# First full version: raw-Bass fused long convolution (kernel generation, Toeplitz matmuls) with an int8-style gated FFN, pipelined over five engines

A Trainium2 kernel in raw Bass, reviewed for correctness before it was run.

## The reference

~~~python
import numpy as np
import jax
import jax.numpy as jnp
def _softmax(x, axis=-1):
    return jax.nn.softmax(x, axis=axis)
def _gelu(x):
    return jax.nn.gelu(x, approximate=True)
def _silu(x):
    return jax.nn.silu(x)
def _sigmoid(x):
    return jax.nn.sigmoid(x)
def _layernorm(x, axis=-1, eps=1e-05):
    m = jnp.mean(x, axis=axis, keepdims=True)
    v = jnp.var(x, axis=axis, keepdims=True)
    return (x - m) / jnp.sqrt(v + eps)
def _scatter_add(tgt, idx, src, axis=0):
    return tgt.at[idx].add(src)
def _segment_sum(src, seg, n):
    return jax.ops.segment_sum(src, seg, n)
kernel_name = 'mk_adaln_ffn_d1_seqx_r2_647b9e'
def setup_inputs(seed: int=0):
    np.random.seed(seed)
    _w = jnp.asarray
    def _rec_inputs():
        import jax
        import jax.numpy as jnp
        _rk = jax.random.key(seed)
        x = -0.0003929 + 0.9999 * jax.random.normal(jax.random.fold_in(_rk, 1), (32, 128, 2048), jnp.float32)
        _lenS = 128 - jax.random.randint(jax.random.fold_in(_rk, 7), (32,), 0, max(1, 128 // 4) + 1, jnp.int32)
        _lenS2 = 128 - jax.random.randint(jax.random.fold_in(_rk, 8), (32,), 0, max(1, 128 // 4) + 1, jnp.int32)
        itok_B_78_3631 = jax.random.randint(jax.random.fold_in(_rk, 11), (32,), 78, 1816, jnp.int32)
        return (x, itok_B_78_3631)
    x, itok_B_78_3631 = _rec_inputs()
    def _L0_cond_setup():
        import math
        import jax, jax.numpy as jnp
        import numpy as np
        B, H, N, L = (16, 128, 64, 2048)
        DT_MIN, DT_MAX = (0.001, 0.1)
        def _get_kernel(log_dt, C, log_A_real, A_imag, length):
            dt = jnp.exp(log_dt)
            Cc = C[..., 0] + 1j * C[..., 1]
            A = -jnp.exp(log_A_real) + 1j * A_imag
            dtA = A * dt[:, None]
            Ct = Cc * (jnp.exp(dtA) - 1.0) / A
            P = dtA[:, :, None] * jnp.arange(length, dtype=jnp.float32)
            K = 2.0 * jnp.einsum('hn,hnl->hl', Ct, jnp.exp(P)).real
            return K
        key = jax.random.key(seed)
        ks = jax.random.split(key, 5)
        u = jax.random.normal(ks[0], (B, H, L), dtype=jnp.float32)
        log_dt = jax.random.uniform(ks[1], (H,), dtype=jnp.float32) * (math.log(DT_MAX) - math.log(DT_MIN)) + math.log(DT_MIN)
        C = jax.random.normal(ks[2], (H, N, 2), dtype=jnp.float32)
        log_A_real = jnp.log(0.5 * jnp.ones((H, N), dtype=jnp.float32))
        A_imag = math.pi * jnp.broadcast_to(jnp.arange(N, dtype=jnp.float32), (H, N))
        D = jax.random.normal(ks[3], (H,), dtype=jnp.float32)
        length = jax.random.randint(ks[4], (B,), 1, L + 1, dtype=jnp.int32)
        return {'u': u, 'log_dt': log_dt, 'C': C, 'log_A_real': log_A_real, 'A_imag': A_imag, 'D': D, 'length': length}
    _L0_cond_all = _L0_cond_setup()
    _L0_cond_in = {k: v for k, v in _L0_cond_all.items() if k in ('log_dt', 'C', 'log_A_real', 'A_imag', 'D')}
    del _L0_cond_all
    def _L0_ffn_setup():
        import jax, jax.numpy as jnp
        import numpy as np
        H = 2048
        I = 1024
        SWIGLU_LIMIT = 10.0
        QMAX = 127.0
        def _quantize_weight(w):
            s = jnp.maximum(jnp.max(jnp.abs(w), axis=1) / QMAX, 1e-08)
            q = jnp.clip(jnp.round(w / s[:, None]), -QMAX, QMAX)
            return (q.astype(jnp.float32), s.astype(jnp.float32))
        def _dynamic_quant(x, inv_smooth):
            xs = x.astype(jnp.float32) * inv_smooth
            scale = jnp.maximum(jnp.max(jnp.abs(xs), axis=-1, keepdims=True) / QMAX, 1e-08)
            q = jnp.clip(jnp.round(xs / scale), -QMAX, QMAX)
            return (q, scale)
        def _quant_gemm(q, x_scale, w_q, w_scale):
            acc = q @ w_q.T
            return acc * x_scale * w_scale[None, :]
        key = jax.random.key(seed)
        ks = jax.random.split(key, 4)
        x = jax.random.normal(ks[0], (2, 2048, H), dtype=jnp.float32)
        w_gate, s_wgate = _quantize_weight(jax.random.normal(ks[1], (I, H)) * 0.02)
        w_up, s_wup = _quantize_weight(jax.random.normal(ks[2], (I, H)) * 0.02)
        w_down, s_wdown = _quantize_weight(jax.random.normal(ks[3], (H, I)) * 0.02)
        inv_gate = jnp.ones((H,), jnp.float32)
        inv_up = jnp.ones((H,), jnp.float32)
        inv_inter = jnp.ones((I,), jnp.float32)
        return {'x': x, 'w_gate': w_gate, 's_wgate': s_wgate, 'w_up': w_up, 's_wup': s_wup, 'w_down': w_down, 's_wdown': s_wdown, 'inv_gate': inv_gate, 'inv_up': inv_up, 'inv_inter': inv_inter}
    _L0_ffn_all = _L0_ffn_setup()
    _L0_ffn_in = {k: v for k, v in _L0_ffn_all.items() if k in ('w_gate', 's_wgate', 'w_up', 's_wup', 'w_down', 's_wdown', 'inv_gate', 'inv_up', 'inv_inter')}
    del _L0_ffn_all
    return {'x': x, 'itok_B_78_3631': itok_B_78_3631, 'L0_cond_log_dt': _L0_cond_in['log_dt'], 'L0_cond_C': _L0_cond_in['C'], 'L0_cond_log_A_real': _L0_cond_in['log_A_real'], 'L0_cond_A_imag': _L0_cond_in['A_imag'], 'L0_cond_D': _L0_cond_in['D'], 'L0_ffn_w_gate': _L0_ffn_in['w_gate'], 'L0_ffn_s_wgate': _L0_ffn_in['s_wgate'], 'L0_ffn_w_up': _L0_ffn_in['w_up'], 'L0_ffn_s_wup': _L0_ffn_in['s_wup'], 'L0_ffn_w_down': _L0_ffn_in['w_down'], 'L0_ffn_s_wdown': _L0_ffn_in['s_wdown'], 'L0_ffn_inv_gate': _L0_ffn_in['inv_gate'], 'L0_ffn_inv_up': _L0_ffn_in['inv_up'], 'L0_ffn_inv_inter': _L0_ffn_in['inv_inter']}
def reference(x, itok_B_78_3631, L0_cond_log_dt, L0_cond_C, L0_cond_log_A_real, L0_cond_A_imag, L0_cond_D, L0_ffn_w_gate, L0_ffn_s_wgate, L0_ffn_w_up, L0_ffn_s_wup, L0_ffn_w_down, L0_ffn_s_wdown, L0_ffn_inv_gate, L0_ffn_inv_up, L0_ffn_inv_inter):
    import jax
    import jax.numpy as jnp
    def _L0_cond_ref(u, log_dt, C, log_A_real, A_imag, D, length):
        import math
        import jax, jax.numpy as jnp
        import numpy as np
        B, H, N, L = (16, 128, 64, 2048)
        DT_MIN, DT_MAX = (0.001, 0.1)
        def _get_kernel(log_dt, C, log_A_real, A_imag, length):
            dt = jnp.exp(log_dt)
            Cc = C[..., 0] + 1j * C[..., 1]
            A = -jnp.exp(log_A_real) + 1j * A_imag
            dtA = A * dt[:, None]
            Ct = Cc * (jnp.exp(dtA) - 1.0) / A
            P = dtA[:, :, None] * jnp.arange(length, dtype=jnp.float32)
            K = 2.0 * jnp.einsum('hn,hnl->hl', Ct, jnp.exp(P)).real
            return K
        Bq, Hq, Lq = u.shape
        K = _get_kernel(log_dt, C, log_A_real, A_imag, Lq)
        n = 2 * Lq
        kf = jnp.fft.rfft(K, n=n)
        uf = jnp.fft.rfft(u, n=n)
        y = jnp.fft.irfft(uf * kf[None], n=n)[..., :Lq]
        y = y + u * D[:, None]
        mask = (jnp.arange(Lq)[None, :] < length[:, None]).astype(u.dtype)
        return y * mask[:, None, :]
    def _L0_ffn_ref(x, w_gate, s_wgate, w_up, s_wup, w_down, s_wdown, inv_gate, inv_up, inv_inter):
        import jax, jax.numpy as jnp
        import numpy as np
        H = 2048
        I = 1024
        SWIGLU_LIMIT = 10.0
        QMAX = 127.0
        def _quantize_weight(w):
            s = jnp.maximum(jnp.max(jnp.abs(w), axis=1) / QMAX, 1e-08)
            q = jnp.clip(jnp.round(w / s[:, None]), -QMAX, QMAX)
            return (q.astype(jnp.float32), s.astype(jnp.float32))
        def _dynamic_quant(x, inv_smooth):
            xs = x.astype(jnp.float32) * inv_smooth
            scale = jnp.maximum(jnp.max(jnp.abs(xs), axis=-1, keepdims=True) / QMAX, 1e-08)
            q = jnp.clip(jnp.round(xs / scale), -QMAX, QMAX)
            return (q, scale)
        def _quant_gemm(q, x_scale, w_q, w_scale):
            acc = q @ w_q.T
            return acc * x_scale * w_scale[None, :]
        orig_shape = x.shape
        x_flat = x.reshape(-1, H).astype(jnp.bfloat16)
        qg, sg = _dynamic_quant(x_flat, inv_gate)
        qu, su = _dynamic_quant(x_flat, inv_up)
        gate_out = _quant_gemm(qg, sg, w_gate, s_wgate)
        up_out = _quant_gemm(qu, su, w_up, s_wup)
        inter = jax.nn.silu(gate_out) * up_out
        inter = jnp.clip(inter, -SWIGLU_LIMIT, SWIGLU_LIMIT).astype(jnp.bfloat16)
        qi, si = _dynamic_quant(inter, inv_inter)
        out = _quant_gemm(qi, si, w_down, s_wdown)
        return out.reshape(orig_shape)
    x = x + _L0_ffn_ref(_L0_cond_ref(x, L0_cond_log_dt, L0_cond_C, L0_cond_log_A_real, L0_cond_A_imag, L0_cond_D, itok_B_78_3631), L0_ffn_w_gate, L0_ffn_s_wgate, L0_ffn_w_up, L0_ffn_s_wup, L0_ffn_w_down, L0_ffn_s_wdown, L0_ffn_inv_gate, L0_ffn_inv_up, L0_ffn_inv_inter)
    return x
_drawn_inputs = setup_inputs
def setup_inputs(seed=0):
    import zlib
    import numpy as np
    out = dict(_drawn_inputs(seed))
    spreads = {'L0_cond_log_A_real': (-0.6931471824645996, 0.2),
     'L0_ffn_inv_gate': (1.0, 0.2),
     'L0_ffn_inv_up': (1.0, 0.2),
     'L0_ffn_inv_inter': (1.0, 0.2)}
    factors = {}
    for name, (base, spread) in spreads.items():
        noise = np.random.default_rng([zlib.crc32(name.encode()), seed]).standard_normal(out[name].shape)
        drawn = base * np.exp(spread * noise) if base else spread * noise
        out[name] = jnp.asarray(drawn.astype(out[name].dtype))
    for name, factor in factors.items():
        out[name] = (out[name] * factor).astype(out[name].dtype)
    return out
~~~

## The kernel

A first version; none has passed the check yet.

The kernel builds the SSM convolution kernel on chip from powers of z held in two tables. It stores that kernel as an fp16 high/low pair in DRAM and applies it to each channel as Toeplitz matmuls. Every four channels form one 128-token tile, which is masked, transposed, quantised, sent through the gate, up and down matmuls and added to x. A three-stage software pipeline (conv of group i, gate/up of i-1, down of i-2) runs under hand-written semaphores, and set-up scratch is laid over the main-loop buffers to fit SBUF.

~~~python
import math
import concourse.bass as bass
from concourse import mybir
from contextlib import ExitStack
F32 = mybir.dt.float32
BF16 = mybir.dt.bfloat16
F16 = mybir.dt.float16
I32 = mybir.dt.int32
ALU = mybir.AluOpType
ACT = mybir.ActivationFunctionType
AX = mybir.AxisListType
B, H, L = 32, 128, 2048
INNER = 1024
P = 128
NB = L // P
CPG = P // B
GROUPS = H // CPG
COLS = NB * B
MODES = 64
KIN = INNER // P
QMAX = 127.0
ROUND = 1.5 * 2.0 ** 23
KSCALE = 128.0
LIMIT = 10.0
PAD = P
KROW = PAD + L
NC_E, NC_F = 64, 32
LOG_E, LOG_F = 6, 5
NPOW = LOG_E + LOG_F
KBATCH = 8
NKB = H // KBATCH
ITEMS = 2 * NPOW + 2
ROUNDS = -(-(ITEMS + 1) // 4)
TWO_PI = 2.0 * math.pi
C1 = 6.28125
C2 = 0.0019350051879882812
C3 = TWO_PI - C1 - C2
LN2_HI = 0.693359375
LN2_LO = math.log(2.0) - LN2_HI
def program(nc, x_tok, x_conv, lens, log_dt, c_ri, log_ar, a_im, d_row, w_gate, s_gate, w_up, s_up,
            w_down, s_down, inv_gate, inv_up, inv_inter, out):
    ctx = ExitStack()
    with ctx:
        def sb(name, shape, dt):
            return ctx.enter_context(nc.sbuf_tensor(name, shape, dt))
        def ps(name, shape, dt):
            return ctx.enter_context(nc.psum_tensor(name, shape, dt))
        def sem(name):
            return ctx.enter_context(nc.semaphore(name))
        kpad = nc.dram_tensor("kpad", (H, 2, KROW), F16, kind="Internal")
        wg = sb("wg", [P, NB, INNER], BF16)
        wu = sb("wu", [P, NB, INNER], BF16)
        wd = sb("wd", [P, KIN, L], BF16)
        inv_gu = sb("inv_gu", [P, 2, L], F32)
        inv_i = sb("inv_i", [P, INNER], F32)
        sw_g = sb("sw_g", [P, INNER], F32)
        sw_u = sb("sw_u", [P, INNER], F32)
        sw_d = sb("sw_d", [P, L], F32)
        mask = sb("mask", [P, COLS], BF16)
        ident = sb("ident", [P, P], BF16)
        toep = sb("toep", [P, 2, 2, L], F16)
        xc = sb("xc", [P, 2, COLS], F32)
        u = sb("u", [P, 2, 2, COLS], F16)
        y = sb("y", [P, NB, CPG, B], BF16)
        xs = sb("xs", [P, 2, L], F32)
        q = sb("q", [P, 2, L], BF16)
        qT = sb("qT", [P, 2, NB, P], BF16)
        qi = sb("qi", [P, INNER], BF16)
        xo = sb("xo", [P, L], F32)
        amax = sb("amax", [P, 2], F32)
        sc = sb("sc", [P, 2], F32)
        rs = sb("rs", [P, 2], F32)
        amax_i = sb("amax_i", [P, 1], F32)
        sc_i = sb("sc_i", [P, 1], F32)
        rs_i = sb("rs_i", [P, 1], F32)
        hgate = xs[:, 0, 0:INNER]
        hup = xs[:, 0, INNER:L]
        hb = xs[:, 1, 0:INNER // 2].bitcast(BF16)
        xsi = xs[:, 1, INNER:L]
        qiT = sb("qiT", [P, KIN, P], BF16)
        e_tab = wd[:, :, :].rearrange("p a b -> p (a b)").bitcast(F32).rearrange(
            "p (r c h) -> p r c h", r=2, c=NC_E)
        f_tab = xs[:, :, :].rearrange("p a b -> p (a b)").rearrange("p (r a h) -> p r a h", r=2, a=NC_F)
        tmp = toep[:, :, :, :].rearrange("p a b c -> p (a b c)").bitcast(F32).rearrange(
            "p (r c h) -> p r c h", r=2, h=MODES)
        zpad = xo[:, 0:(ITEMS + 2) * MODES].rearrange("p (k n) -> p k n", n=MODES)
        zbase = zpad[:, 1:1 + ITEMS, :]
        nz = NPOW * MODES
        qf = q[:, :, :].rearrange("p a b -> p (a b)").bitcast(F32)
        qTf = qT[:, :, :, :].rearrange("p a b c -> p (a b c)").bitcast(F32)
        pw_x, pw_t = qf[:, 0:nz], qf[:, nz:2 * nz]
        pw_n, pw_f = qTf[:, 0:nz], qTf[:, nz:2 * nz]
        zt = qTf[:, 0:24 * MODES].rearrange("p (k h) -> p k h", h=MODES)
        yf = y[:, :, :, :].rearrange("p a b c -> p (a b c)").bitcast(F32)
        pw_q = yf[:, 0:nz]
        xcf = xc[:, :, :].rearrange("p a b -> p (a b)")
        cin = xcf[:, 0:2 * MODES].rearrange("p (n r) -> p n r", r=2)
        ar = xcf[:, 128:192]
        ai = xcf[:, 192:256]
        sm = [xcf[:, 256 + 64 * k:320 + 64 * k] for k in range(10)]
        ea = xcf[:, 900:965]
        identf = toep[:, 0, 0, 0:256].bitcast(F32)
        kst = q[:, :, :].rearrange("p a b -> p (a b)").bitcast(F16).rearrange(
            "p (s g h c) -> p s g h c", s=4, g=2, h=KBATCH)
        iota_t = xs[:, 0, 0:COLS].bitcast(I32)
        len_t = xs[:, 0, COLS:COLS + B].bitcast(I32)
        drow = sb("drow", [1, H], F32)
        zero = sb("zero", [P, 2, PAD], F16)
        halfpi = sb("halfpi", [P, 1], F32)
        conv_ps = ps("conv_ps", [P, 2, COLS], F32)
        tp_ps = ps("tp_ps", [P, 2, 1024], BF16)
        mm_ps = ps("mm_ps", [P, 4, 512], F32)
        mm_bf = mm_ps[:, :, :].rearrange("p a b -> p (a b)").bitcast(BF16).rearrange("p (a b) -> p a b", a=4)
        par_in = sem("par_in")
        drow_in = sem("drow_in")
        tab_in = sem("tab_in")
        len_in = sem("len_in")
        w_in = sem("w_in")
        wd_in = sem("wd_in")
        id_step = sem("id_step")
        iota_set = sem("iota_set")
        zero_set = sem("zero_set")
        zero_out = sem("zero_out")
        prep = sem("prep")
        sin_done = sem("sin_done")
        zb_ready = sem("zb_ready")
        zt_ps = sem("zt_ps")
        zt_sb = sem("zt_sb")
        tabs_ready = sem("tabs_ready")
        k_ps = sem("k_ps")
        k_fixed = sem("k_fixed")
        k_hi = sem("k_hi")
        k_lo = sem("k_lo")
        k_out = [sem(f"k_out{s}") for s in range(4)]
        mask_ready = sem("mask_ready")
        toep_in = [sem(f"toep_in{s}") for s in range(2)]
        xc_in = [sem(f"xc_in{s}") for s in range(2)]
        u_hi = sem("u_hi")
        u_lo = sem("u_lo")
        conv_done = sem("conv_done")
        y_ready = sem("y_ready")
        yT_done = sem("yT_done")
        xs_ready = sem("xs_ready")
        amax_ready = sem("amax_ready")
        sc_ready = sem("sc_ready")
        rs_ready = sem("rs_ready")
        t_ready = sem("t_ready")
        q_ready = sem("q_ready")
        qT_done = sem("qT_done")
        qT_sb = sem("qT_sb")
        gu_done = sem("gu_done")
        g_scaled = sem("g_scaled")
        u_scaled = sem("u_scaled")
        silu_done = sem("silu_done")
        in_step = sem("in_step")
        ti_ready = sem("ti_ready")
        qi_ready = sem("qi_ready")
        qiT_done = sem("qiT_done")
        qiT_sb = sem("qiT_sb")
        dn_done = sem("dn_done")
        o_scaled = sem("o_scaled")
        o_ready = sem("o_ready")
        xo_in = sem("xo_in")
        o_out = sem("o_out")
        kp = kpad.ap() if hasattr(kpad, "ap") else kpad
        block = ctx.enter_context(nc.Block())
        @block.sync
        def _(sp):
            sp.dma_start(ea[:, 0:1], log_dt.rearrange("(h o) -> h o", o=1)).then_inc(par_in, 16)
            sp.dma_start(ea[:, 1:1 + MODES], log_ar).then_inc(par_in, 16)
            sp.dma_start(ai, a_im).then_inc(par_in, 16)
            sp.dma_start(cin, c_ri).then_inc(par_in, 16)
            sp.dma_start(drow[:, :], d_row.rearrange("(o h) -> o h", o=1)).then_inc(drow_in, 16)
            sp.dma_start(len_t, lens.partition_broadcast(P)).then_inc(len_in, 16)
            for row, src in ((inv_gu[:, 0, :], inv_gate), (inv_gu[:, 1, :], inv_up), (inv_i[:, :], inv_inter),
                             (sw_g[:, :], s_gate), (sw_u[:, :], s_up), (sw_d[:, :], s_down)):
                sp.dma_start(row, src.partition_broadcast(P)).then_inc(tab_in, 16)
            sp.wait_ge(zero_set, 1)
            sp.dma_start(kp[:, :, 0:PAD], zero[:, :, :]).then_inc(zero_out, 16)
            for n in range(NKB):
                sp.wait_ge(k_hi, n + 1)
                sp.wait_ge(k_lo, n + 1)
                for g in range(2):
                    dst = kp[n * KBATCH:(n + 1) * KBATCH, g, PAD:KROW].rearrange("h (a c) -> a h c", c=NC_E)
                    sp.dma_start(dst, kst[0:NC_F, n % 4, g, :, :]).then_inc(k_out[n % 4], 16)
            sp.wait_ge(zero_out, 16)
            for s in range(4):
                sp.wait_ge(k_out[s], 32 * (NKB // 4))
            def group(i, g_conv, g_out):
                if g_conv:
                    for c in range(CPG):
                        j = CPG * i + c
                        if not (isinstance(i, int) and j < 2):
                            sp.wait_ge(u_hi, j - 1)
                            sp.wait_ge(u_lo, j - 1)
                        sp.dma_start(xc[:, c % 2, :], x_conv[j, :, :]).then_inc(xc_in[c % 2], 16)
                        if not (isinstance(i, int) and j < 2):
                            sp.wait_ge(conv_done, j - 1)
                        src = bass.AP(kpad, 1 + j * (2 * KROW), [[1, P], [KROW, 2], [1, L]])
                        sp.dma_start(toep[:, c % 2, :, :], src).then_inc(toep_in[c % 2], 16)
                        if g_out and c == 1:
                            if not (isinstance(i, int) and i == 2):
                                sp.wait_ge(o_out, 16 * (i - 2))
                            sp.dma_start(xo[:, :], x_tok[i - 2, :, :]).then_inc(xo_in, 16)
                elif g_out:
                    sp.wait_ge(o_out, 16 * (i - 2))
                    sp.dma_start(xo[:, :], x_tok[i - 2, :, :]).then_inc(xo_in, 16)
                if g_out:
                    sp.wait_ge(o_ready, 4 * (i - 2) + 4)
                    sp.dma_start(out[i - 2, :, :], xo[:, :]).then_inc(o_out, 16)
            group(0, True, False)
            group(1, True, False)
            group(2, True, True)
            with sp.Fori(3, GROUPS) as i:
                group(i, True, True)
            group(GROUPS, False, True)
            group(GROUPS + 1, False, True)
            sp.wait_ge(o_out, 16 * GROUPS)
        @block.gpsimd
        def _(pool):
            pool.memset(identf, 0.0).then_inc(id_step, 1)
            pool.memset(ident[:, :], 0.0).then_inc(id_step, 1)
            pool.memset(zero[:, :, :], 0.0).then_inc(zero_set, 1)
            pool.memset(halfpi[:, :], math.pi / 2).then_inc(id_step, 1)
            pool.wait_ge(id_step, 3)
            for m in (identf, ident[:, :]):
                pool.affine_select(out=m, in_=m, compare_op=ALU.not_equal, fill=1.0, base=0,
                                   pattern=[[-1, P]], channel_multiplier=1).then_inc(id_step, 1)
            pool.iota(iota_t.rearrange("p (i b) -> p i b", b=B), pattern=[[P, NB], [0, B]], base=0,
                      channel_multiplier=1).then_inc(iota_set, 1)
            for k in range(0, NB, 4):
                for w, src in ((wg, w_gate), (wu, w_up)):
                    pool.dma_start(w[:, k:k + 4, :], src[k:k + 4, :, :].rearrange("k p n -> p k n")).then_inc(w_in, 16)
            pool.wait_ge(k_ps, NKB)
            for k in range(0, KIN, 2):
                pool.dma_start(wd[:, k:k + 2, :], w_down[k:k + 2, :, :].rearrange("k p n -> p k n")).then_inc(wd_in, 16)
            def low_parts(i):
                for c in range(CPG):
                    j = CPG * i + c
                    pool.wait_ge(u_hi, j + 1)
                    pool.tensor_tensor(out=u[:, c % 2, 1, :], in0=xc[:, c % 2, :], in1=u[:, c % 2, 0, :],
                                       op=ALU.subtract).then_inc(u_lo, 1)
            with pool.Fori(0, GROUPS) as i:
                low_parts(i)
        @block.scalar
        def _(act):
            act.wait_ge(sin_done, 1)
            act.activation(pw_t, pw_t, ACT.Sin).then_inc(sin_done, 1)
            act.wait_ge(id_step, 5)
            act.activation(pw_f, pw_f, ACT.Sin, scale=-1.0, bias=halfpi[:, 0:1]).then_inc(sin_done, 1)
            for n in range(NKB):
                act.wait_ge(k_fixed, n + 1)
                if n >= 4:
                    act.wait_ge(k_out[n % 4], 32 * (n // 4))
                act.activation(kst[0:NC_F, n % 4, 0, :, :].rearrange("p h c -> p (h c)"),
                               mm_ps[0:NC_F, n % 4, :], ACT.Copy).then_inc(k_hi, 1)
            def high_part(i, c):
                j = CPG * i + c
                s = c % 2
                act.wait_ge(xc_in[s], 16 * ((CPG * i + c - s) // 2 + 1) if isinstance(i, int)
                            else 32 * i + 16 * (c // 2 + 1))
                if not (isinstance(i, int) and j < 2):
                    act.wait_ge(conv_done, j - 1)
                act.activation(u[:, s, 0, :], xc[:, s, :], ACT.Copy).then_inc(u_hi, 1)
            def group(i, g_conv, g_mid, g_out):
                if g_conv:
                    high_part(i, 1)
                if g_out:
                    act.wait_ge(ti_ready, i - 1)
                    if not (isinstance(i, int) and i == 2):
                        act.wait_ge(qiT_done, i - 2)
                    act.activation(qi[:, :], xsi, ACT.Copy, bias=-ROUND).then_inc(qi_ready, 1)
                if g_conv:
                    high_part(i, 2)
                if g_mid:
                    act.wait_ge(t_ready, 2 * i - 1)
                    if not (isinstance(i, int) and i == 1):
                        act.wait_ge(qT_done, 4 * i - 4)
                    act.activation(q[:, 0, :], xs[:, 0, :], ACT.Copy, bias=-ROUND).then_inc(q_ready, 1)
                if g_out:
                    act.wait_ge(qiT_done, i - 1)
                    act.activation(qiT[:, :, :].rearrange("p k t -> p (k t)"), mm_bf[:, 3, :],
                                   ACT.Copy).then_inc(qiT_sb, 1)
                if g_mid:
                    act.wait_ge(t_ready, 2 * i)
                    act.activation(q[:, 1, :], xs[:, 1, :], ACT.Copy, bias=-ROUND).then_inc(q_ready, 1)
                if g_conv:
                    high_part(i, 3)
                if g_mid:
                    for n in range(4):
                        act.wait_ge(qT_done, 4 * (i - 1) + n + 1)
                        if n == 0 and not (isinstance(i, int) and i == 1):
                            act.wait_ge(gu_done, 4 * (i - 1))
                        bank = tp_ps[:, n, :] if n < 2 else mm_bf[:, n - 2, :]
                        act.activation(qT[:, n // 2, 8 * (n % 2):8 * (n % 2) + 8, :].rearrange("p k t -> p (k t)"),
                                       bank, ACT.Copy).then_inc(qT_sb, 1)
                if g_conv and not (isinstance(i, int) and i == GROUPS - 1):
                    high_part(i + 1, 0)
                if g_mid:
                    for n in range(2):
                        act.wait_ge(g_scaled, 2 * (i - 1) + n + 1)
                        half = hgate[:, 512 * n:512 * n + 512]
                        act.activation(half, half, ACT.Silu).then_inc(silu_done, 1)
            high_part(0, 0)
            group(0, True, False, False)
            group(1, True, True, False)
            group(2, True, True, True)
            with act.Fori(3, GROUPS - 1) as i:
                group(i, True, True, True)
            group(GROUPS - 1, True, True, True)
            group(GROUPS, False, True, True)
            group(GROUPS + 1, False, False, True)
        @block.vector
        def _(dve):
            steps = [0]
            def then(ins):
                steps[0] += 1
                ins.then_inc(prep, 1)
                dve.wait_ge(prep, steps[0])
            def exp_of(dst, x, t, n, f, r):
                then(dve.tensor_scalar(x, x, -87.0, 88.0, ALU.max, ALU.min))
                then(dve.tensor_scalar(t, x, 1.0 / math.log(2.0), ROUND, ALU.mult, ALU.add))
                then(dve.tensor_scalar(n, t, -ROUND, None, ALU.add))
                then(dve.scalar_tensor_tensor(out=f, in0=n, scalar=-LN2_HI, in1=x, op0=ALU.mult, op1=ALU.add))
                then(dve.scalar_tensor_tensor(out=f, in0=n, scalar=-LN2_LO, in1=f, op0=ALU.mult, op1=ALU.add))
                then(dve.tensor_scalar(t.bitcast(I32), n, 127.0, None, ALU.add))
                then(dve.tensor_scalar(t.bitcast(I32), t.bitcast(I32), 23, None, ALU.logical_shift_left))
                then(dve.tensor_scalar(r, f, 1.0 / math.factorial(7), None, ALU.mult))
                for k in range(6, 0, -1):
                    then(dve.scalar_tensor_tensor(out=r, in0=r, scalar=1.0 / math.factorial(k), in1=f,
                                                  op0=ALU.add, op1=ALU.mult))
                then(dve.scalar_tensor_tensor(out=dst, in0=r, scalar=1.0, in1=t, op0=ALU.add, op1=ALU.mult))
            dve.wait_ge(par_in, 64)
            n1 = MODES + 1
            exp_of(ea, ea, pw_t[:, 0:n1], pw_n[:, 0:n1], pw_f[:, 0:n1], pw_q[:, 0:n1])
            dt = ea[:, 0:1]
            then(dve.tensor_scalar(ar, ea[:, 1:n1], -1.0, None, ALU.mult))
            px = pw_x.rearrange("p (k n) -> p k n", n=MODES)
            pt = pw_t.rearrange("p (k n) -> p k n", n=MODES)
            then(dve.tensor_scalar(px[:, 0, :], ar, dt, None, ALU.mult))
            for k in range(1, NPOW):
                then(dve.tensor_scalar(px[:, k, :], px[:, 0, :], 2.0 ** k, None, ALU.mult))
            mag = pw_x
            exp_of(mag, pw_x, pw_t, pw_n, pw_f, pw_q)
            then(dve.tensor_scalar(pt[:, 0, :], ai, dt, None, ALU.mult))
            for k in range(1, NPOW):
                then(dve.tensor_scalar(pt[:, k, :], pt[:, 0, :], 2.0 ** k, None, ALU.mult))
            then(dve.tensor_scalar(pw_n, pw_t, 1.0 / TWO_PI, ROUND, ALU.mult, ALU.add))
            then(dve.tensor_scalar(pw_n, pw_n, -ROUND, None, ALU.add))
            for part in (C1, C2, C3):
                then(dve.scalar_tensor_tensor(out=pw_t, in0=pw_n, scalar=-part, in1=pw_t, op0=ALU.mult, op1=ALU.add))
            then(dve.tensor_scalar(pw_t, pw_t, -3.1415925, 3.1415925, ALU.max, ALU.min))
            then(dve.scalar_tensor_tensor(out=pw_f, in0=pw_t, scalar=-1.0, in1=pw_t, op0=ALU.mult, op1=ALU.max))
            dve.engine_nop().then_inc(sin_done, 1) if False else dve.tensor_copy(sm[9], ar).then_inc(sin_done, 1)
            dve.wait_ge(sin_done, 3)
            zb = zbase.rearrange("p (k r) n -> p k r n", r=2)
            dve.memset(zpad[:, 0, :], 0.0)
            dve.memset(zpad[:, ITEMS + 1, :], 0.0)
            mk, sk, ck = (v.rearrange("p (k n) -> p k n", n=MODES) for v in (mag, pw_t, pw_f))
            then(dve.tensor_tensor(out=zb[:, 0:NPOW, 0, :], in0=mk, in1=ck, op=ALU.mult))
            then(dve.scalar_tensor_tensor(out=zb[:, 0:LOG_E, 1, :], in0=mk[:, 0:LOG_E, :], scalar=-1.0,
                                          in1=sk[:, 0:LOG_E, :], op0=ALU.mult, op1=ALU.mult))
            then(dve.tensor_tensor(out=zb[:, LOG_E:NPOW, 1, :], in0=mk[:, LOG_E:NPOW, :],
                                   in1=sk[:, LOG_E:NPOW, :], op=ALU.mult))
            zr0, zc0 = zb[:, 0, 0, :], zb[:, 0, 1, :]
            c0, c1 = cin[:, :, 0], cin[:, :, 1]
            wr, nr, ni, den, t0, t1 = sm[0], sm[1], sm[2], sm[3], sm[4], sm[5]
            then(dve.tensor_scalar(wr, zr0, -1.0, None, ALU.add))
            then(dve.tensor_tensor(out=nr, in0=c0, in1=wr, op=ALU.mult))
            then(dve.tensor_tensor(out=t0, in0=c1, in1=zc0, op=ALU.mult))
            then(dve.tensor_tensor(out=nr, in0=nr, in1=t0, op=ALU.add))
            then(dve.tensor_tensor(out=ni, in0=c1, in1=wr, op=ALU.mult))
            then(dve.tensor_tensor(out=t0, in0=c0, in1=zc0, op=ALU.mult))
            then(dve.tensor_tensor(out=ni, in0=ni, in1=t0, op=ALU.subtract))
            then(dve.tensor_tensor(out=den, in0=ar, in1=ar, op=ALU.mult))
            then(dve.tensor_tensor(out=t0, in0=ai, in1=ai, op=ALU.mult))
            then(dve.tensor_tensor(out=den, in0=den, in1=t0, op=ALU.add))
            then(dve.reciprocal(den, den))
            then(dve.tensor_tensor(out=t0, in0=nr, in1=ar, op=ALU.mult))
            then(dve.tensor_tensor(out=t1, in0=ni, in1=ai, op=ALU.mult))
            then(dve.tensor_tensor(out=t0, in0=t0, in1=t1, op=ALU.add))
            then(dve.scalar_tensor_tensor(out=zb[:, NPOW, 0, :], in0=t0, scalar=2.0 * KSCALE, in1=den,
                                          op0=ALU.mult, op1=ALU.mult))
            then(dve.tensor_tensor(out=t0, in0=ni, in1=ar, op=ALU.mult))
            then(dve.tensor_tensor(out=t1, in0=nr, in1=ai, op=ALU.mult))
            then(dve.tensor_tensor(out=t0, in0=t0, in1=t1, op=ALU.subtract))
            dve.scalar_tensor_tensor(out=zb[:, NPOW, 1, :], in0=t0, scalar=2.0 * KSCALE, in1=den,
                                     op0=ALU.mult, op1=ALU.mult).then_inc(zb_ready, 1)
            dve.wait_ge(iota_set, 1)
            dve.wait_ge(len_in, 16)
            dve.tensor_tensor(out=mask[:, :].rearrange("p (i b) -> p i b", b=B),
                              in0=iota_t.rearrange("p (i b) -> p i b", b=B),
                              in1=len_t.unsqueeze(1).to_broadcast([P, NB, B]), op=ALU.is_lt).then_inc(mask_ready, 1)
            for r in range(ROUNDS):
                dve.wait_ge(zt_ps, r + 1)
                for half in range(2):
                    w0, w1 = max(4 * r, 1 - half), min(4 * r + 4, ITEMS + 1 - half)
                    rows = slice(64 * half, 64 * half + 64)
                    src = mm_ps[rows, r % 4, :].rearrange("p (k h) -> p k h", h=P)[:, w0 - 4 * r:w1 - 4 * r,
                                                                                   64 * half:64 * half + 64]
                    if w1 > w0:
                        last = dve.tensor_copy(zt[rows, w0 - 1 + half:w1 - 1 + half, :], src)
                last.then_inc(zt_sb, 1)
            dve.wait_ge(zt_sb, ROUNDS)
            dve.wait_ge(mask_ready, 1)
            def grow(tab, count, item):
                lo, hi = slice(0, count), slice(count, 2 * count)
                zr = zt[:, item, :].unsqueeze(1).to_broadcast([P, count, MODES])
                zi = zt[:, item + 1, :].unsqueeze(1).to_broadcast([P, count, MODES])
                dve.tensor_tensor(out=tab[:, 0, hi, :], in0=tab[:, 0, lo, :], in1=zr, op=ALU.mult)
                dve.tensor_tensor(out=tmp[:, 0, lo, :], in0=tab[:, 1, lo, :], in1=zi, op=ALU.mult)
                dve.tensor_tensor(out=tab[:, 1, hi, :], in0=tab[:, 0, lo, :], in1=zi, op=ALU.mult)
                then(dve.tensor_tensor(out=tmp[:, 1, lo, :], in0=tab[:, 1, lo, :], in1=zr, op=ALU.mult))
                dve.tensor_tensor(out=tab[:, 0, hi, :], in0=tab[:, 0, hi, :], in1=tmp[:, 0, lo, :], op=ALU.subtract)
                then(dve.tensor_tensor(out=tab[:, 1, hi, :], in0=tab[:, 1, hi, :], in1=tmp[:, 1, lo, :], op=ALU.add))
            dve.memset(e_tab[:, 0, 0, :], 1.0)
            then(dve.memset(e_tab[:, 1, 0, :], 0.0))
            then(dve.tensor_copy(f_tab[:, :, 0, :], zt[:, 22:24, :]))
            for k in range(LOG_E):
                grow(e_tab, 2 ** k, 2 * k)
            for k in range(LOG_F):
                grow(f_tab, 2 ** k, 2 * (LOG_E + k))
            dve.memset(amax[:, :], 0.0).then_inc(tabs_ready, 1)
            dve.wait_ge(drow_in, 16)
            then(dve.tensor_scalar(drow[:, :], drow[:, :], KSCALE, None, ALU.mult))
            for n in range(NKB):
                dve.wait_ge(k_ps, n + 1)
                first = mm_ps[0:1, n % 4, :].rearrange("p (h c) -> p h c", c=NC_E)[:, :, 0]
                dve.tensor_tensor(out=first, in0=first, in1=drow[:, n * KBATCH:(n + 1) * KBATCH],
                                  op=ALU.add).then_inc(k_fixed, 1)
                dve.wait_ge(k_hi, n + 1)
                dve.tensor_tensor(out=kst[0:NC_F, n % 4, 1, :, :].rearrange("p h c -> p (h c)"),
                                  in0=mm_ps[0:NC_F, n % 4, :],
                                  in1=kst[0:NC_F, n % 4, 0, :, :].rearrange("p h c -> p (h c)"),
                                  op=ALU.subtract).then_inc(k_lo, 1)
            dve.wait_ge(tab_in, 96)
            def y_rows(i, c):
                j = CPG * i + c
                dve.wait_ge(conv_done, j + 1)
                if c == 0 and not (isinstance(i, int) and i == 0):
                    dve.wait_ge(yT_done, 2 * i)
                dve.scalar_tensor_tensor(out=y[:, :, c, :], in0=conv_ps[:, c % 2, :].rearrange("p (i b) -> p i b", b=B),
                                         scalar=1.0 / KSCALE, in1=mask[:, :].rearrange("p (i b) -> p i b", b=B), op0=ALU.mult,
                                         op1=ALU.mult).then_inc(y_ready, 1)
            def group(i, g_conv, g_mid, g_out):
                if g_conv:
                    y_rows(i, 0)
                if g_mid:
                    m = i - 1
                    dve.wait_ge(yT_done, 2 * i)
                    if not (isinstance(i, int) and i == 1):
                        dve.wait_ge(qi_ready, i - 1)
                    for g in range(2):
                        dve.tensor_tensor(out=xs[:, g, :], in0=tp_ps[:, :, :].rearrange("p a b -> p (a b)"),
                                          in1=inv_gu[:, g, :], op=ALU.mult).then_inc(xs_ready, 1)
                    dve.wait_ge(xs_ready, 2 * i)
                    dve.tensor_reduce(amax[:, :], xs[:, :, :], axis=AX.X, op=ALU.max,
                                      apply_absolute_value=True).then_inc(amax_ready, 1)
                if g_conv:
                    y_rows(i, 1)
                if g_mid:
                    dve.wait_ge(amax_ready, i)
                    dve.tensor_scalar(sc[:, :], amax[:, :], 1.0 / QMAX, 1e-8, ALU.mult, ALU.max).then_inc(sc_ready, 1)
                    dve.wait_ge(sc_ready, i)
                    dve.reciprocal(rs[:, :], sc[:, :]).then_inc(rs_ready, 1)
                    dve.wait_ge(rs_ready, i)
                    for g in range(2):
                        dve.tensor_scalar(xs[:, g, :], xs[:, g, :], rs[:, g:g + 1], ROUND, ALU.mult,
                                          ALU.add).then_inc(t_ready, 1)
                if g_out:
                    o = i - 2
                    dve.wait_ge(xo_in, 16 * (i - 1))
                    for n in range(4):
                        part = slice(512 * n, 512 * n + 512)
                        dve.wait_ge(dn_done, 4 * o + n + 1)
                        dve.scalar_tensor_tensor(out=mm_ps[:, n, :], in0=mm_ps[:, n, :], scalar=sc_i[:, 0:1],
                                                 in1=sw_d[:, part], op0=ALU.mult, op1=ALU.mult).then_inc(o_scaled, 1)
                        dve.wait_ge(o_scaled, 4 * o + n + 1)
                        dve.tensor_tensor(out=xo[:, part], in0=mm_ps[:, n, :], in1=xo[:, part],
                                          op=ALU.add).then_inc(o_ready, 1)
                if g_conv:
                    y_rows(i, 2)
                    y_rows(i, 3)
                if g_mid:
                    for n in range(2):
                        part = slice(512 * n, 512 * n + 512)
                        dve.wait_ge(gu_done, 4 * m + 2 * n + 1)
                        if n == 0:
                            dve.wait_ge(q_ready, 2 * i)
                        dve.scalar_tensor_tensor(out=hgate[:, part], in0=mm_ps[:, 2 * n, :], scalar=sc[:, 0:1],
                                                 in1=sw_g[:, part], op0=ALU.mult, op1=ALU.mult).then_inc(g_scaled, 1)
                        dve.wait_ge(gu_done, 4 * m + 2 * n + 2)
                        dve.scalar_tensor_tensor(out=hup[:, part], in0=mm_ps[:, 2 * n + 1, :], scalar=sc[:, 1:2],
                                                 in1=sw_u[:, part], op0=ALU.mult, op1=ALU.mult).then_inc(u_scaled, 1)
                    dve.wait_ge(silu_done, 2 * i)
                    dve.wait_ge(u_scaled, 2 * i)
                    dve.tensor_tensor(out=hgate, in0=hgate, in1=hup, op=ALU.mult).then_inc(in_step, 1)
                    dve.wait_ge(in_step, 6 * m + 1)
                    dve.tensor_scalar(hb, hgate, LIMIT, -LIMIT, ALU.min, ALU.max).then_inc(in_step, 1)
                    dve.wait_ge(in_step, 6 * m + 2)
                    dve.tensor_tensor(out=xsi, in0=hb, in1=inv_i[:, :], op=ALU.mult).then_inc(in_step, 1)
                    dve.wait_ge(in_step, 6 * m + 3)
                    dve.tensor_reduce(amax_i[:, :], xsi, axis=AX.X, op=ALU.max,
                                      apply_absolute_value=True).then_inc(in_step, 1)
                    dve.wait_ge(in_step, 6 * m + 4)
                    dve.tensor_scalar(sc_i[:, :], amax_i[:, :], 1.0 / QMAX, 1e-8, ALU.mult, ALU.max).then_inc(in_step, 1)
                    dve.wait_ge(in_step, 6 * m + 5)
                    dve.reciprocal(rs_i[:, :], sc_i[:, :]).then_inc(in_step, 1)
                    dve.wait_ge(in_step, 6 * m + 6)
                    dve.tensor_scalar(xsi, xsi, rs_i[:, 0:1], ROUND, ALU.mult, ALU.add).then_inc(ti_ready, 1)
            group(0, True, False, False)
            group(1, True, True, False)
            with dve.Fori(2, GROUPS) as i:
                group(i, True, True, True)
            group(GROUPS, False, True, True)
            group(GROUPS + 1, False, False, True)
        @block.tensor
        def _(pe):
            pe.wait_ge(id_step, 5)
            pe.wait_ge(zb_ready, 1)
            for r in range(ROUNDS):
                if r >= 4:
                    pe.wait_ge(zt_sb, r - 3)
                for k in range(min(4, ITEMS + 1 - 4 * r)):
                    src = zpad[:, 4 * r + k:4 * r + k + 2, :].rearrange("p k n -> p (k n)")
                    last = pe.transpose(mm_ps[:, r % 4, P * k:P * k + P], src, identf)
                last.then_inc(zt_ps, 1)
            pe.wait_ge(tabs_ready, 1)
            for n in range(NKB):
                if n >= 4:
                    pe.wait_ge(k_lo, n - 3)
                for k in range(KBATCH):
                    h = n * KBATCH + k
                    rows = slice(64 * (h // 64), 64 * (h // 64) + 64)
                    for r in range(2):
                        last = pe.matmul(mm_ps[0:NC_F, n % 4, NC_E * k:NC_E * k + NC_E], f_tab[rows, r, :, h % 64],
                                         e_tab[rows, r, :, h % 64], start=(r == 0), stop=(r == 1))
                last.then_inc(k_ps, 1)
            pe.wait_ge(k_lo, NKB)
            pe.wait_ge(mask_ready, 1)
            def conv(i, c):
                j = CPG * i + c
                s = c % 2
                pe.wait_ge(u_hi, j + 1)
                pe.wait_ge(u_lo, j + 1)
                pe.wait_ge(toep_in[s], 32 * i + 16 * (c // 2 + 1))
                if not (isinstance(i, int) and j < 2):
                    pe.wait_ge(y_ready, j - 1)
                for d in range(NB):
                    n = COLS - d * B
                    for w, v in ((0, 0), (0, 1), (1, 0)):
                        last = pe.matmul(conv_ps[:, s, d * B:COLS], toep[:, s, w, d * P:d * P + P], u[:, s, v, 0:n],
                                         start=(d == 0 and w == 0 and v == 0), stop=(d == NB - 1 and w == 1))
                last.then_inc(conv_done, 1)
            def group(i, g_conv, g_mid, g_out):
                if g_conv:
                    conv(i, 0)
                if g_mid:
                    pe.wait_ge(y_ready, CPG * i)
                    if not (isinstance(i, int) and i == 1):
                        pe.wait_ge(qT_sb, 4 * (i - 1))
                    for half in range(2):
                        for k in range(8):
                            blk = 8 * half + k
                            last = pe.transpose(tp_ps[:, half, P * k:P * k + P], y[:, blk, :, :].rearrange("p c b -> p (c b)"), ident[:, :])
                        last.then_inc(yT_done, 1)
                if g_conv:
                    conv(i, 1)
                if g_out:
                    pe.wait_ge(qi_ready, i - 1)
                    for k in range(KIN):
                        last = pe.transpose(mm_bf[:, 3, P * k:P * k + P], qi[:, P * k:P * k + P], ident[:, :])
                    last.then_inc(qiT_done, 1)
                    pe.wait_ge(qiT_sb, i - 1)
                    if isinstance(i, int) and i == 2:
                        pe.wait_ge(wd_in, 16 * (KIN // 2))
                    for n in range(4):
                        for k in range(KIN):
                            last = pe.matmul(mm_ps[:, n, :], qiT[:, k, :], wd[:, k, 512 * n:512 * n + 512],
                                             start=(k == 0), stop=(k == KIN - 1))
                        last.then_inc(dn_done, 1)
                if g_conv:
                    conv(i, 2)
                if g_mid:
                    pe.wait_ge(q_ready, 2 * i)
                    pe.wait_ge(xs_ready, 2 * i)
                    if g_out:
                        pe.wait_ge(o_ready, 4 * (i - 1))
                    for n in range(4):
                        for k in range(8):
                            blk = 8 * (n % 2) + k
                            bank = tp_ps[:, n, P * k:P * k + P] if n < 2 else mm_bf[:, n - 2, P * k:P * k + P]
                            last = pe.transpose(bank, q[:, n // 2, P * blk:P * blk + P], ident[:, :])
                        last.then_inc(qT_done, 1)
                if g_conv:
                    conv(i, 3)
                if g_mid:
                    pe.wait_ge(qT_sb, 4 * i)
                    if isinstance(i, int) and i == 1:
                        pe.wait_ge(w_in, 16 * 2 * (NB // 4))
                    for n in range(4):
                        w = (wg, wu)[n % 2]
                        for k in range(NB):
                            last = pe.matmul(mm_ps[:, n, :], qT[:, n % 2, k, :],
                                             w[:, k, 512 * (n // 2):512 * (n // 2) + 512],
                                             start=(k == 0), stop=(k == NB - 1))
                        last.then_inc(gu_done, 1)
            group(0, True, False, False)
            group(1, True, True, False)
            group(2, True, True, True)
            with pe.Fori(3, GROUPS) as i:
                group(i, True, True, True)
            group(GROUPS, False, True, True)
            group(GROUPS + 1, False, False, True)
def kernel(x, itok_B_78_3631, L0_cond_log_dt, L0_cond_C, L0_cond_log_A_real, L0_cond_A_imag, L0_cond_D,
           L0_ffn_w_gate, L0_ffn_s_wgate, L0_ffn_w_up, L0_ffn_s_wup, L0_ffn_w_down, L0_ffn_s_wdown,
           L0_ffn_inv_gate, L0_ffn_inv_up, L0_ffn_inv_inter):
    import numpy as np
    import concourse.bacc as bacc
    from concourse.bass_utils import run_bass_kernel_spmd
    x = np.asarray(x)
    t = np.asarray
    x_tok = np.ascontiguousarray(x.transpose(1, 0, 2)).reshape(GROUPS, P, L)
    x_conv = np.ascontiguousarray(x.reshape(B, H, NB, P).transpose(1, 3, 2, 0)[:, ::-1]).reshape(H, P, COLS)
    data = {
        "x_tok": x_tok, "x_conv": x_conv, "lens": t(itok_B_78_3631), "log_dt": t(L0_cond_log_dt),
        "c_ri": t(L0_cond_C), "log_ar": t(L0_cond_log_A_real), "a_im": t(L0_cond_A_imag), "d_row": t(L0_cond_D),
        "w_gate": np.ascontiguousarray(t(L0_ffn_w_gate).T).reshape(NB, P, INNER), "s_gate": t(L0_ffn_s_wgate),
        "w_up": np.ascontiguousarray(t(L0_ffn_w_up).T).reshape(NB, P, INNER), "s_up": t(L0_ffn_s_wup),
        "w_down": np.ascontiguousarray(t(L0_ffn_w_down).T).reshape(KIN, P, L), "s_down": t(L0_ffn_s_wdown),
        "inv_gate": t(L0_ffn_inv_gate), "inv_up": t(L0_ffn_inv_up), "inv_inter": t(L0_ffn_inv_inter),
    }
    nc = bacc.Bacc("TRN2", target_bir_lowering=False, num_devices=1)
    args = {k: nc.dram_tensor(k, a.shape, mybir.dt.from_np(a.dtype), kind="ExternalInput").ap()
            for k, a in data.items()}
    out = nc.dram_tensor("out", (GROUPS, P, L), F32, kind="ExternalOutput").ap()
    program(nc, out=out, **args)
    r = run_bass_kernel_spmd(nc, [data], core_ids=[0])
    got = np.asarray(r.results[0]["out"]).reshape(H, B, L)
    return np.ascontiguousarray(got.transpose(1, 0, 2))
~~~

## The check

The check is the build for the chip, then a run in the instruction-level simulator with its race detector on. The run must end, and the outputs must be finite and agree with the reference within bounds. The ways it can end:

A. it passes
B. a data race: two accesses to the same memory (SBUF, PSUM or DRAM) that nothing orders, a PSUM bank conflict among them
C. a semaphore race: a wait that different increments can meet, or an increment or clear that is not ordered with a wait and can change what the wait sees
D. deadlock or hang: instructions wait on each other for ever, whether the build finds the cycle, the simulator stops, or the run times out
E. NaN or inf turns up in an output or on the way
F. wrong values: finite, but they differ from the reference by more than the check allows
G. a read of memory that was never written or still holds another tile's data, or an access out of bounds
H. the build refuses the kernel: no space, an operand or instruction that the hardware rules do not allow, or a check of the builder such as low-precision accumulation
I. the chip stops the program with an error

## The review, before the run

**Space.** The named SBUF tensors add up to about 211.4 KB per partition. The limit is about 208 KiB (224 KiB less the 16 KiB descriptor scratch), so they fit with about 1.5 KB spare. PSUM is exactly eight banks: `conv_ps` 2, `tp_ps` 2, `mm_ps` 4.

**Set-up aliases.**
- `identf` and `tmp` lie in `toep`. DVE writes `tmp` only after `zt_ps` reaches 7, when the last transpose that uses `identf` is done.
- `iota_t` and `len_t` lie under `f_tab`. `dve.wait_ge(mask_ready, 1)` stands before the first table write.
- `e_tab` lies in `wd`. Pool loads `wd` after `pool.wait_ge(k_ps, NKB)`.
- `kst` lies in `q`. SP waits for `k_out[s]` at 128 before any Toeplitz load, and ACT's first `q` write is downstream of those loads.
- `zpad` in `xo`, `zt` in `qT` and the small operands in `xc` are all dead before SP passes `k_lo` 16.

**K phase.** Bank `n % 4` is rewritten after `k_lo` reaches n-3. ACT waits for `k_out` at 32·(n//4), which is the full total of both DMAs on that slot. DVE's low part waits for `k_hi`, so it inherits that order.

**Main loop, group i.**
- `xc` is reloaded after `u_hi` and `u_lo` reach j-1. `toep` and `u` are rewritten after `conv_done` reaches j-1. `conv_ps` is rewritten after `y_ready` reaches j-1.
- `y` is rewritten after `yT_done` reaches 2i.
- `tp_ps` takes the y transposes after `qT_sb` reaches 4(i-1), and the q transposes after `xs_ready` reaches 2i.
- `mm_ps` bank 3 takes the qi transposes after `qi_ready` reaches i-1, which follows `ti_ready` and so every gate/up read. The down matmuls wait for `qiT_sb`. Banks 0 and 1 take q transposes after `o_ready` reaches 4(i-1). Gate/up waits for `qT_sb` 4i.
- `xs` carries four roles. DVE refills it after `qi_ready` i-1 and overwrites it with `hgate` after `q_ready` 2i. The `in_step` chain has exactly six increments per group.
- `xo` is loaded after `o_out` reaches 16(i-2), and stored after `o_ready` reaches 4(i-1).

**Trips.** DVE runs 0, 1, 2–31, 32, 33. PE and SP run 0–2, 3–31, 32, 33. ACT runs 0–2, 3–30, 31, 32, 33 and skips the lookahead in 31. Final counts agree: `ti_ready` 32, `y_ready` 128, `o_out` 512.

**Deadlock.** ACT's `high_part(i + 1, 0)` needs SP to pass `o_ready` 4(i-1). DVE produces that from down matmuls that need only earlier ACT work. SP's c=3 Toeplitz load needs conv(i,1), which PE runs before the down stage. No cycle was found.

**Indices.** `toep[p, g, d*128+m]` is K[128d+m-(127-p)], which matches the reversed `x_conv`. The largest source index in a row is 2175, inside 2176. The transpose windows fill all 24 items in both 64-row halves, and the one-sided final round is guarded. The E table holds the conjugate, so two accumulating matmuls give the real part.

**PSUM accumulation.** The first conv matmul starts over all 512 columns, and later ones accumulate on sub-ranges. The Trainium skill's PSUM page says the start flag clears written bits over a bank and the written quadrants, so this single start suffices. The K groups that share a bank are closed one after another.

**Numerics.** C1·n and C2·n are exact for n near 3,225. The Sin arguments are clamped inside π. The fp16 pairs give about 22 bits. Magic-constant rounding is ties-to-even, as in the reference. The reciprocal in place of division can flip a few quantised values, with little effect on the result.

**Hardware rules.** Casting DMAs are on Pool. No DVE operation has two PSUM inputs. DVE operands with two SBUF inputs start in the same quadrant. Unstalled DVE writes in `grow` are covered by a later in-order increment.

**Least trust.** The builder surface deserves the least trust: register-valued waits, and the register-offset `bass.AP(kpad, 1 + j * (2 * KROW), ...)` inside `Fori`. After that comes the heavily reused `xs`.

A 60, B 7, C 3, D 4, E 1, F 9, G 2, H 13, I 1.

Forecast: A.

## The result

The version passed the check.

## Why

The check ended cleanly, so the build, termination, race detector and value comparison all held. No earlier try and no run with a part left out is shown. Each "would break" below is read from the code and not run.

**Overlaid scratch.**
- `kst` shares `q`, `e_tab` shares `wd`, and `f_tab` shares `xs`. Every overlay ends at a wait that follows the last reader.
- Pool loads `wd` only after `pool.wait_ge(k_ps, NKB)`, so PE has finished with `e_tab`. Without that wait, the weights could land on a table still being built or read.
- Each slot of `k_out` gets four batches of two DMAs, 128 in all. SP waits for `32 * (NKB // 4)`, which is that total.
- ACT's reuse wait, `32 * (n // 4)`, covers both DMAs of every earlier batch on the slot. A factor of 16 would let a store overlap the next write.

**Shared PSUM banks.** `mm_ps` serves gate/up, the `qi` transposes, down, and half of the `q` transposes.
- The `qi` transposes enter bank 3 after `pe.wait_ge(qi_ready, i - 1)`. That follows `ti_ready`, hence every DVE read of the previous gate/up.
- Down follows `pe.wait_ge(qiT_sb, i - 1)`. The `q` transposes then enter banks 0 and 1 after `pe.wait_ge(o_ready, 4 * (i - 1))`. Without this last wait, PE could write banks that DVE is still scaling.

**`xs` in four roles.** DVE refills it after `dve.wait_ge(qi_ready, i - 1)`, when ACT has read `xsi`. It writes `hgate` after `dve.wait_ge(q_ready, 2 * i)`, when ACT has read both halves. DVE's own read-after-write steps carry `xs_ready`, `amax_ready`, `sc_ready`, `rs_ready`, `o_scaled`, `u_scaled` and six `in_step` counts per group.

**Loop edges.** ACT's loop is `act.Fori(3, GROUPS - 1)`, and group 31 is a Python int, so `high_part(i + 1, 0)` is skipped there. Slot 0 receives 64 `xc` loads, 1,024 counts. With the look-ahead, ACT would wait for 32·32 + 16 = 1,040 and hang.

**Cross-engine order.** In code order:
- SP's wait on `o_ready` closes group i, ahead of the load for conv (i+1, 0).
- ACT's `high_part(i + 1, 0)` follows its `qiT` evacuation.
- PE's down stage follows conv(i, 1).
- DVE's output stage follows `y_rows(i, 1)`.

ACT waits for SP, SP for DVE, DVE for PE's down, and PE for the `qiT` work that ACT has already done. The chain ends there.

**Values.**
- Each source row holds 128 zeros and then K. The offset `1 + j * (2 * KROW)` gives K[128d + m - 127 + p], which matches the reversed `x_conv`. An offset of 0 would shift every tap by one.
- The conv group starts once, `start=(d == 0 and w == 0 and v == 0)`, over all 512 columns. A start at each d would clear the bank's written bits, and later sums would overwrite earlier ones.
- The conjugate sign on the E powers makes the two accumulated products the real part.
- The phase reduction reaches n of about 3,225. C1 and C2 have 8 and 11 significant bits, so both products fit in 24 bits.

**Not settled.** The result gives no error margin, no run time and no measure of how many quantised values moved. It does not show which of the many waits are redundant.

## On a chip

The pass leaves open the accuracy of `ACT.Sin` and `ACT.Silu`: the ScalarE pages describe table fits that are not fp32-exact, and nothing shown compares this kernel on silicon. It also leaves open real timing, including Pool's `u_lo` subtraction: the SBUF page says Pool shares an SBUF port pair with VectorE and that the loser of that lock blocks.

## The review in hindsight

The forecast was right. What supports it is naming, for nearly every overlay and PSUM bank, the last reader and the wait that follows it; the `pw_` scratch in `q`, `qT` and `y` went unnamed. Counting the trips of DVE, PE, SP and ACT, including "skips the lookahead in 31", closed the hang that threatens there. The Toeplitz index and the transpose windows also hold when recomputed. The listed SBUF tensors come to 211,240 bytes before any padding, slightly under the review's figure, and fit.

Two parts were thinner than the rest. The main loop's read-after-write waits inside DVE were mentioned only through `in_step`, though `rs_ready`, `xs_ready` and `o_scaled` carry the same duty. The deadlock paragraph followed two chains and left out DVE's wait on `yT_done` in `y_rows(i, 0)`. That one is safe: PE runs conv(i, 0) and then needs `y_ready` 4i, which DVE finished in group i-1, and, after group 1, `qT_sb` 4(i-1), which PE already waited for in group i-1.

The 13 on H rested on unfamiliar builder forms, not on a rule that a line broke. The register-offset access pattern and the register-valued waits were accepted.

## What to carry to other kernels

When set-up scratch is laid over main-loop buffers, list for each overlay its last reader on each engine and the wait that follows it, and check that the wait counts every DMA sharing that semaphore. In a hand-synchronised software pipeline, count each semaphore's total over peeled and looped trips, and check the look-ahead in the last trip against what is ever produced. For accumulation over sub-ranges of a PSUM bank, see that one start opens the accumulation and that no later matmul in it starts again, because the PSUM page says a start clears the written bits of the whole bank on the quadrants it writes.
